# A change to a kernel

A Trainium2 kernel in raw Bass. Each change is traced through the code before it is run; then its result is given, and at the end why.

## The inputs

From the reference program:

~~~python
kernel_name = 'mk_perceiver_d2_seqx_r4_3e1d93'
~~~

The reference program's inputs, by name, type and shape:

~~~text
x: float32 [2, 64, 1024]
ctx_4096: float32 [2, 1024, 1024]
L0_xattn_x1_scale: float32 [1]
L0_xattn_x1_zp: float32 [1]
L0_xattn_x2_scale: float32 [1]
L0_xattn_x2_zp: float32 [1]
L0_attn_W_in: float32 [4096, 1024]
L0_attn_conv_w: float32 [2048, 4]
L0_attn_conv_b: float32 [2048]
L0_attn_Wx: float32 [96, 2048]
L0_attn_dt_ln_w: float32 [64]
L0_attn_b_ln_w: float32 [16]
L0_attn_c_ln_w: float32 [16]
L0_attn_Wdt: float32 [2048, 64]
L0_attn_dt_bias: float32 [2048]
L0_attn_A: float32 [2048, 16]
L0_attn_D_param: float32 [2048]
L0_attn_W_out: float32 [1024, 2048]
L0_ffn_W_base: float32 [1024, 1024]
L0_ffn_b_base: float32 [1024]
L0_ffn_W_router: float32 [8, 1024]
L0_ffn_A: float32 [8, 16, 1024]
L0_ffn_B: float32 [8, 1024, 16]
L1_xattn_Wq: float32 [1024, 1024]
L1_xattn_bq: float32 [1024]
L1_xattn_Wk: float32 [1024, 1024]
L1_xattn_bk: float32 [1024]
L1_attn_Wq: float32 [1024, 1024]
L1_attn_Wk: float32 [1024, 256]
L1_attn_Wv: float32 [1024, 256]
L1_attn_Wo: float32 [1024, 1024]
L1_ffn_up: float32 [16, 64, 256]
L1_ffn_down: float32 [16, 256, 64]
L1_ffn_perm: int32 [1024]
~~~

## The kernel

This version passes the check below. Parts that the changes do not touch are left out, as marked.

~~~python
from contextlib import ExitStack
import concourse.bass as bass
from concourse import mybir
ALU = mybir.AluOpType
ACT = mybir.ActivationFunctionType
AX = mybir.AxisListType.X
F32 = mybir.dt.float32
BF16 = mybir.dt.bfloat16
F32R = mybir.dt.float32r
I32 = mybir.dt.int32
U8 = mybir.dt.uint8
P = 128
B, L = 2, 64
D = 1024
KT = D // P
UK = 4
UN = 512
UNIT = UK * UN
SPARE = 2
SLOTS = 7
LN_EPS = 1e-5
DI = 2048
DT = DI // P
NS = 16
R = 64
CK = 4
NB = 2 * DI // UN
SSM = R + 2 * NS
RMS_EPS = 1e-6
GD = UN // P
NG = DT // GD
HN = NS // 2
STEPS = 2 * DT
DIRECT = 1
STATES = 4
QUAD = 4
U_SPLIT = (2, 3, 4)
Z_AT = (2, 6)
DU_AT = (4, 10, 16)
GATE_AT = (8, 13, 19, 30)
GATE_TILE_AT = (2, 4, 6, 8, 10, 12, 14, 16, 18, 20, 21, 22, 24, 25, 26, 27)
GATE_HALF = 2
NE, RANK = 8, 16
LORA_SCALE = 2.0
XSCALE = 1.0 / 32.0
H, HKV, DH = 32, 8, 32
GQ = H // HKV
ASCALE = float(DH) ** -0.5
MH, MD, MM = 16, 64, 256
QMID = 128.0
# ... lines 51 to 64 left out
def perceiver(nc, dram, out):
# ... lines 66 to 71 left out
    with ExitStack() as stack:
        def sb(name, shape, dtype=F32):
            return stack.enter_context(nc.sbuf_tensor(name, shape, dtype))
        def sem(name):
            return stack.enter_context(nc.semaphore(name))
# ... lines 77 to 82 left out
        with nc.sbuf_tensor("arena_halves", [P, 24576], F32R) as arena_r:
            pass
        arena = sb("arena", [P, 24576])
        with nc.sbuf_tensor("rounded", [P, 4 * DI], F32R) as rounded:
# ... lines 87 to 89 left out
        psum = stack.enter_context(nc.psum_tensor("psum", [P, 8, 512], F32))
        def carve(tile, start, *dims):
            size = 1
            for d in dims:
                size *= d
            ap = tile[:, start:start + size]
            if len(dims) == 2:
                ap = ap.rearrange("p (a b) -> p a b", a=dims[0])
            if len(dims) == 3:
                ap = ap.rearrange("p (a b c) -> p a b c", a=dims[0], b=dims[1])
            return ap
# ... lines 101 to 151 left out
        uT = arena[:, 0:DT * B * (L + 3)].rearrange("p (k b t) -> p k b t", k=DT, b=B)
        zbuf = carve(arena, 0, NG, UN)
        uc = carve(arena, 2144, DT, P)
        delta = carve(arena, 4192, DT, P)
# ... lines 156 to 295 left out
        reduced = sem("reduced")
        yg_ready = sem("yg_ready")
        sg_high_ready = sem("sg_high_ready")
        sg_low_ready = sem("sg_low_ready")
# ... lines 300 to 366 left out
        def uses(*signals, split=False):
            nonlocal middle
            for signal in signals:
                if signal is None:
                    middle += 1
                    signal = (unit_used, middle)
                if split:
                    split_units.append(len(last_use))
                    split_done.append(signal)
                    signal = (unit_low, len(split_done))
                last_use.append(signal)
# ... lines 378 to 405 left out
        def place(n):
            if slot_of[n] > SLOTS:
                return ring_spare[:, slot_of[n] - SLOTS - 1, :]
            return ring_more if slot_of[n] == SLOTS else ring[:, slot_of[n], :]
        def before(n):
            return max(m for m in range(n) if slot_of[m] == slot_of[n])
        def slot(n):
            return place(n).rearrange("p (k n) -> p k n", k=UK)
        def arrived(eng, n):
            if n in spare:
                eng.wait_ge(unit_in[SLOTS + 1], 16 * SPARE)
            else:
                eng.wait_ge(unit_in[slot_of[n]], 16 * slot_of[:n + 1].count(slot_of[n]))
        def code_parts(n):
            return (slice(0, UNIT // 2), slice(UNIT // 2, UNIT)) if n == 7 else (slice(0, UNIT),)
        def proj_bank(j):
            return j % 3 if j <= NG else 4
        def turn_bank(j):
            return 3 + j % 2 if j < NG else 5
        def z_bank(g):
            return 6 + g if g < 2 else 5
        def input_bank(s, b):
            return 2 * (s % 2) + b
        def y_bank(q):
            return 6 + q % 2
        def rows_of(b):
            return slice(L * b, L * b + L)
        def wide(ap, count):
            n = ap.shape[1]
            return ap.rearrange("p (u n) -> p u n", u=1).to_broadcast([P, count, n])
        def along(ap, count):
            n = ap.shape[1]
            return ap.rearrange("p (n u) -> p n u", u=1).to_broadcast([P, n, count])
# ... lines 439 to 466 left out
        def _(pool):
# ... lines 468 to 475 left out
            def rstd_of(n):
                pool.wait_ge(var_ready, n + 1)
                pool.tensor_tensor(rstd[:, n:n + 1], var_eps, minus_half[:, 0:1], ALU.pow).then_inc(rstd_ready, 1)
# ... lines 479 to 484 left out
            def q(ins):
                q_steps[0] += 1
                ins.then_inc(q_step, 1)
                pool.wait_ge(q_step, q_steps[0])
# ... lines 489 to 505 left out
            def time_by_u(g):
                pool.wait_ge(delta_ready, g + 1)
                v = slice(GD * g, GD * g + GD)
                pool.tensor_tensor(zbuf[:, g, :].rearrange("p (k t) -> p k t", k=GD), delta[:, v, :], uc[:, v, :],
                                   ALU.mult).then_inc(du_ready, 1)
            def gate_y(q):
                pool.wait_ge(y_skipped, q + 1)
                v = slice(2 * q, 2 * q + 2)
                pool.tensor_tensor(sg[:, v, :], sg[:, v, :], uc[:, v, :], ALU.mult).then_inc(yg_ready, 1)
            for s in range(STEPS - DIRECT):
                pool.wait_ge(scan_done, s + 1)
# ... lines 517 to 536 left out
            rstd_of(4)
            for r in range(GQ):
                pool.wait_ge(hmax_ready, r + 1)
                v = aprob[:, r, :, :]
                pool.tensor_tensor(v, v, along(hmax[:, r, :], L), ALU.subtract).then_inc(as_ready, 1)
            rstd_of(5)
        @block.scalar
        def _(act):
            steps = [0]
            def step(ins):
                steps[0] += 1
                ins.then_inc(act_step, 1)
                act.wait_ge(act_step, steps[0])
            act.dma_start(quant, dram["quant"].to_broadcast([P, 4])).then_inc(quant_in, 16)
            act.dma_start(tri, dram["tri"]).then_inc(tri_in, 16)
            act.wait_ge(const_ready, 3)
            step(act.activation(const_warm, const_warm, ACT.Identity))
            act.wait_ge(scales_ready, 1)
            for n in range(8):
                if n == 2:
                    act.wait_ge(q1_ready, 1)
                    act.activation(codes_junk, h[:, :], ACT.Copy, accum_out=q_sum).then_inc(q_summed, 1)
                arrived(act, n)
                if n >= 2:
                    act.wait_ge(ctx_coded, n - 1)
                for cols in code_parts(n):
                    act.activation(ctx_code[:, n % 2, cols], ring[:, slot_of[n], cols], ACT.Identity, bias=quant[:, 3:4],
                                   scale=qrec[:, 1:2]).then_inc(ctx_scaled, 1)
            def left_high(turned, count):
                for half in range(2):
                    act.wait_ge(turned, count + half - 1)
                    v = slice(4 * half, 4 * half + 4)
                    act.activation(split[:, 0, v, :], psum[:, 6 + half, :], ACT.Copy).then_inc(hs_high, 1)
            act.wait_ge(hT_psum, 1)
            act.activation(hT[:, 0:4, :], psum[:, 6, :], ACT.Copy).then_inc(hT_lo, 1)
            act.wait_ge(hT_lo, 1)
            act.activation(split[:, 0, 0:4, :], hT[:, 0:4, :], ACT.Copy).then_inc(u_left_high, 1)
            act.wait_ge(hT_hi, 1)
            act.activation(split[:, 0, 4:8, :], hT[:, 4:8, :], ACT.Copy).then_inc(u_left_high, 1)
            def u_high(m):
                n = first["w_in"] + U_SPLIT[m]
                arrived(act, n)
                act.activation(u_halves[m][:, 0, :, :], slot(n), ACT.Copy).then_inc(u_unit_high, 1)
            u_high(0)
            u_high(1)
            def proj_copy(j):
                act.wait_ge(proj_psum, j + 1)
                if j >= 3:
                    act.wait_ge(projT_psum, j - 2)
                if j == 0:
                    act.wait_ge(rstd_ready, 2)
                act.activation(proj[:, j % 3, :], psum[:, proj_bank(j), :], ACT.Copy, scale=rstd[:, 1:2]).then_inc(proj_sb, 1)
            def half_tanh(n):
                act.wait_ge(conv_half, n + 1)
                if n >= 2:
                    act.wait_ge(gated, n - 1)
                v = uc[:, GD * n:GD * n + GD, :].rearrange("p k t -> p (k t)")
                act.activation(tanh[:, n % 2, :], v, ACT.Tanh).then_inc(tanh_ready, 1)
            def gate_tanh(q):
                act.wait_ge(projT_psum, NG + q + 1)
                act.wait_ge(gated, NG + q - 1)
                act.activation(tanh[:, q % 2, :], psum[:, turn_bank(NG + q), :], ACT.Tanh, scale=0.5).then_inc(tanh_ready, 1)
            def softplus_exp(g):
                act.wait_ge(z_psum, g + 1)
                v = delta[:, GD * g:GD * g + GD, :]
                act.activation(v, psum[:, z_bank(g), :].rearrange("p (k t) -> p k t", k=GD), ACT.Abs).then_inc(z_abs, 1)
                act.wait_ge(z_abs, g + 1)
                act.activation(v, v, ACT.Exp, scale=-1.0).then_inc(z_exp, 1)
            def softplus_log(g):
                act.wait_ge(z_exp, g + 1)
                v = delta[:, GD * g:GD * g + GD, :]
                act.activation(v, v, ACT.Ln, bias=1.0).then_inc(softlog, 1)
            def du_copy(g):
                act.wait_ge(duT_psum, g + 1)
                act.activation(du[:, UN * g:UN * g + UN], psum[:, 5, :], ACT.Copy).then_inc(du_copied, 1)
            def c_copy(c):
                act.wait_ge(c_psum, 2)
                act.activation(cwide[:, UN * c:UN * c + UN], psum[:, c, :], ACT.Copy).then_inc(c_ready, 1)
            def last_tap(g):
                act.wait_ge(projT_read, g + 1)
                for k in range(GD * g, GD * g + GD):
                    last = act.activation(uc[:, k, :].rearrange("p (b t) -> p b t", b=B), uT[:, k, :, CK - 1:], ACT.Identity,
                                          bias=conv_b[:, k:k + 1], scale=conv_w[:, k, CK - 1:CK])
                last.then_inc(first_tap, 1)
            proj_copy(0)
            u_high(2)
            last_tap(0)
            for j in range(1, 3):
                proj_copy(j)
                half_tanh(j - 1)
                last_tap(j)
            proj_copy(3)
            half_tanh(2)
            half_tanh(3)
            proj_copy(4)
            act.wait_ge(dtT_psum, 1)
            act.wait_ge(const_ready, 5)
            act.activation(dtT[0:R, :], psum[0:R, 5, 128:256], ACT.Copy).then_inc(dtT_ready, 1)
            act.preload_act_table_set("natural_log_exp_and_others")
            def decay(s, between=None):
                k = s // 2
                act.wait_ge(delta_ready, k // GD + 1)
                if s == 0:
                    act.wait_ge(edge_zero, 2)
                if s >= 3:
                    act.wait_ge(scan_done, s - 2)
                for n in range(HN):
                    if n == HN // 2 and between:
                        between()
                    to = dA[:, s % 3, :].rearrange("p (b n t) -> p b n t", b=B, n=HN)[:, :, n, 1:]
                    of = delta[:, k, :].rearrange("p (b t) -> p b t", b=B)[:, :, 1:]
                    state_no = HN * (s % 2) + n
                    last = act.activation(to, of, ACT.Exp, scale=a_par[:, k, state_no:state_no + 1])
                last.then_inc(dA_ready, 1)
            softplus_exp(0)
            softplus_log(0)
            softplus_exp(1)
            decay(0, lambda: du_copy(0))
            c_copy(3)
            decay(1)
            proj_copy(5)
            softplus_log(1)
            decay(2)
            def gated_high(g):
                act.wait_ge(yg_ready, 2 * g + 2)
                v = slice(GD * g, GD * g + GD)
                act.activation(sg_high[:, v, :], sg[:, v, :], ACT.Copy).then_inc(sg_high_ready, 1)
            def high(m):
                arrived(act, split_units[m])
                if m >= 3:
                    act.wait_ge(*split_done[m - 3])
                if m % 3 == 2 and split_units[m - 3] < spare[0] < split_units[m]:
                    act.wait_ge(*last_use[spare[-1]])
                act.activation(unit_halves[m % 3][:, 0, :, :], slot(split_units[m]), ACT.Copy).then_inc(unit_high, 1)
            for s in range(3, STEPS):
                decay(s)
                if s - 1 in Z_AT:
                    softplus_exp(2 + Z_AT.index(s - 1))
                    softplus_log(2 + Z_AT.index(s - 1))
                if s - 1 in DU_AT:
                    du_copy(DU_AT.index(s - 1) + 1)
                if s == 17:
                    proj_copy(6)
                if s - 1 in GATE_AT:
                    gate_tanh(GATE_AT.index(s - 1))
                if s == 29:
                    proj_copy(7)
                if s == 30:
                    gated_high(GATE_HALF)
                if s == 26:
                    act.wait_ge(du_copied, NG)
                    act.dma_start(lora_b, dram["lora_b"]).then_inc(rank_in, 16)
                    act.dma_start(w_ar, dram["w_ar"]).then_inc(rank_in, 16)
                    act.dma_start(b_base, dram["b_base"].to_broadcast([P, D])).then_inc(bias_in, 16)
                    act.dma_start(bq, dram["bq"].to_broadcast([P, D])).then_inc(bias_in, 16)
                    act.dma_start(bk, dram["bk"].to_broadcast([P, D])).then_inc(bias_in, 16)
            high(0)
            act.wait_ge(gated, NB)
            act.dma_start(permi, dram["perm_row"].to_broadcast([P, D])).then_inc(perm_in, 16)
            act.dma_start(perm_coli, dram["perm_col"]).then_inc(perm_in, 16)
            act.wait_ge(dbu_ready, STEPS)
            act.wait_ge(reduced, STEPS - STATES + 1)
            high(1)
            gated_high(3)
            for m in range(2, 7):
                high(m)
            left_high(hT_psum, 4)
            for half in range(2):
                act.wait_ge(hs_low, half + 1)
                act.activation(hT[:, 4 * half:4 * half + 4, :], psum[:, 6 + half, :], ACT.Copy).then_inc(hT_sum, 1)
            high(7)
            high(8)
            act.wait_ge(exp_bias, 1)
            act.activation(gate, logit, ACT.Exp, bias=top).then_inc(exp_ready, 1)
            act.wait_ge(gT_psum, 1)
            act.activation(lora_gT, psum[:, 5, 0:P], ACT.Copy).then_inc(gT_ready, 1)
            high(9)
            high(10)
            left_high(hT_psum, 6)
            high(11)
            high(12)
            def query_high(half):
                act.wait_ge(xqT_psum, half + 1)
                act.activation(xq_split[:, 0, 4 * half:4 * half + 4, :], psum[:, 4 + half, :], ACT.Copy).then_inc(xs_high, 1)
            query_high(0)
            high(13)
            high(14)
            query_high(1)
            high(15)
            act.wait_ge(xk_psum, 1)
            act.activation(xk[:, 0:UN], psum[:, 2, :], ACT.Copy).then_inc(xk_lo, 1)
            act.wait_ge(xkT_psum, 1)
            act.activation(xkT[:, 0:4, :], psum[:, 6, :], ACT.Copy).then_inc(xkT_lo, 1)
            act.wait_ge(exp_bias, 2)
            for nh in range(2):
                act.activation(prob[:, nh * UN:nh * UN + UN], psum[:, nh, :], ACT.Exp, bias=sbias, scale=XSCALE,
                               accum_out=ssum2[:, nh:nh + 1]).then_inc(prob_ready, 1)
            act.wait_ge(probT_psum, 1)
            act.activation(probT[:, 0:4, :], psum[:, 4, :], ACT.Copy).then_inc(probT_lo, 1)
            high(16)
            high(17)
            left_high(hT_psum, 8)
            high(18)
            high(19)
            high(20)
            act.wait_ge(krot_ready, 1)
            act.wait_ge(rstd_ready, 5)
            for r in range(GQ):
                last = act.activation(krep[:, :, r, :], krot.rearrange("p (g d) -> p g d", g=HKV), ACT.Copy, scale=rstd[:, 4:5])
            last.then_inc(krep_ready, 1)
            for b in range(B):
                rows = slice(L * b, L * b + L)
                to = vdup[rows, b, :].rearrange("p (h d) -> p h d", h=HKV)
                act.activation(to[:, :, 0:DH], psum[rows, 0, 256:512].rearrange("p (h d) -> p h d", h=HKV),
                               ACT.Copy, scale=rstd[rows, 4:5]).then_inc(v_ready, 1)
            high(21)
            for n in range(2):
                act.wait_ge(akT_psum, n + 1)
                act.activation(akT[:, 4 * n:4 * n + 4, :], psum[:, 4 + n, :], ACT.Copy).then_inc(akT_ready, 1)
            for n in range(2):
                high(22 + n)
                act.wait_ge(aqT_psum, n + 1)
                act.activation(aqT[:, 4 * n:4 * n + 4, :], psum[:, 6 - 2 * n, :], ACT.Copy).then_inc(aqT_ready, 1)
            for r in range(GQ):
                act.wait_ge(as_ready, r + 1)
                act.activation(aprob[:, r, :, :], aprob[:, r, :, :], ACT.Exp).then_inc(ap_ready, 1)
                if r % 2:
                    act.wait_ge(apT_psum, r)
                    act.activation(aprobT[:, 4 * r - 4:4 * r, :], psum[:, 3 + r, :], ACT.Copy).then_inc(apT_even, 1)
            high(24)
            left_high(attnT_psum, 2)
            high(25)
            left_high(hT_psum, 10)
            act.preload_act_table_set("gelu_and_others")
            act.wait_ge(g_psum, 1)
            act.wait_ge(rstd_ready, 6)
            act.activation(picked[:, 0:UN], psum[:, 4, :], ACT.Copy, scale=rstd[:, 5:6]).then_inc(picked_lo, 1)
            act.wait_ge(gT_turned, 1)
            act.activation(gT[:, 0:4, :], psum[:, 6, :], ACT.Copy).then_inc(g_lo, 1)
            for q in range(4):
                for r in range(2):
                    act.wait_ge(up_psum, q + 1)
                    to = hidden[:, 4 * q + r:4 * q + r + 3:2, :, :]
                    act.activation(to, psum[:, 4 * r + q, :].rearrange("p (h m t) -> p h m t", h=2, m=2),
                                   ACT.Gelu).then_inc(hidden_ready, 1)
            act.wait_ge(down_psum, 1)
            act.activation(split[:, 0, 0:4, :], psum[:, 0, :], ACT.Copy).then_inc(o_high, 1)
        @block.tensor
        def _(pe):
            def transpose4(bank, tile, first_col, signal):
                for k in range(4):
                    c = first_col + P * k
                    last = pe.transpose(psum[:, bank, P * k:P * k + P], tile[:, c:c + P], ident[:, :])
                last.then_inc(signal, 1)
            def idle_products(bank, count):
                for _ in range(count):
                    pe.matmul(psum[:, bank, 0:P], ident[:, :], ident[:, :], start=True, stop=True)
            pe.wait_ge(const_ready, 3)
            for half in range(2):
                pe.wait_ge(q1_ready, 1)
                transpose4(6 + half, h, UN * half, q1_psum)
            pe.wait_ge(q1T_ready, 2)
            for nh in range(2):
                for kh in range(2):
                    for b in range(B):
                        u = 4 * nh + 2 * kh + b
                        pe.wait_ge(ctx_coded, u + 1)
                        rows = slice(L * b, L * b + L)
                        for k in range(UK):
                            if u == 7 and k == UK // 2:
                                pe.wait_ge(ctx_coded, 9)
                            right = q2[:, u, UN * k:UN * k + UN]
                            at = dict(start=(kh == 0 and k == 0), stop=(kh == 1 and k == UK - 1))
                            if u < 7 or k < UK // 2:
                                pe.matmul(psum[rows, nh, :], q1T[:, UK * kh + k, rows], right, **at)
                            last = pe.matmul(psum[rows, 2 + nh, :], ones64, right, **at)
                last.then_inc(q_done, 1)
            for k in range(UK // 2, UK):
                last = pe.matmul(psum[L:P, 1, :], q1T[:, UK + k, L:P], q2[:, 7, UN * k:UN * k + UN], start=False,
                                 stop=(k == UK - 1))
            last.then_inc(q_done, 1)
            def split_products(bank, left, m, k0, start, stop, signal, hook=None, fresh=None):
                if fresh:
                    pe.wait_ge(fresh[0], fresh[2])
                pe.wait_ge(unit_low, m + 1)
                unit = unit_halves[m % 3]
                for k in range(UK):
                    for w in range(2):
                        pe.matmul(psum[:, bank, :], left(0, k0 + k), unit[:, w, k, :], start=(start and k == 0 and w == 0),
                                  stop=False)
                if fresh:
                    pe.wait_ge(fresh[1], fresh[2])
                if hook:
# ... lines 830 to 834 left out
            def left_half(a, k):
                return split[:, a, k, :]
            def transpose_h(n):
                for half in range(2):
                    pe.wait_ge(h_ready, 2 * n + half + 1)
                    transpose4(6 + half, h, UN * half, hT_psum)
            idle_products(4, 5)
            transpose_h(1)
            def turn(j):
                pe.wait_ge(proj_sb, j + 1)
                if j >= 2 and j < NG:
                    pe.wait_ge(projT_read, j - 1)
                if j == NG:
                    pe.wait_ge(delta_ready, 4)
                if j > NG:
                    pe.wait_ge(du_copied, min(j - NG + 2, NG))
                if j == NB - 1:
                    pe.wait_ge(gated, NB - 1)
                transpose4(turn_bank(j), proj[:, j % 3, :], 0, projT_psum)
            w_in = first["w_in"]
            def w_in_product(j, k):
                u = 2 * j + k // UK
                if k == 0 and j >= 3:
                    pe.wait_ge(*((proj_sb, j - 2) if j <= NG else (proj_sb, j) if j > NG + 1 else (projT_read, NG)))
                at = dict(start=(k == 0), stop=(k == KT - 1))
                if u in U_SPLIT:
# ... lines 861 to 876 left out
                if k % UK == UK - 1:
                    last.then_inc(proj_psum if k == KT - 1 else unit_used, 1)
            gate_tiles = iter([(j, k) for j in range(NG, NB) for k in range(KT)])
            def gate_products(count):
                for _ in range(count):
                    w_in_product(*next(gate_tiles))
            def small_projection(g):
                if g == 0:
                    pe.wait_ge(mamba_in, 48)
                pe.wait_ge(gated, g + 1)
                for k in range(GD * g, GD * g + GD):
                    last = pe.matmul(psum[:, 5, 0:SSM], uc[:, k, :], wxT[:, k, :], start=(k == 0), stop=(k == DT - 1))
                if g == NG - 1:
                    last.then_inc(ssm_psum, 1)
            def time_steps(g):
                if g == 0:
                    pe.wait_ge(const_ready, 5)
                    pe.wait_ge(dtT_ready, 1)
                if g >= 2:
                    pe.wait_ge(du_copied, g - 1)
                for k in range(GD * g, GD * g + GD):
                    last = pe.matmul(psum[:, z_bank(g), P * (k % GD):P * (k % GD) + P], wdtT[0:R + 1, P * k:P * k + P],
                                     dtT[0:R + 1, :], start=True, stop=True)
                last.then_inc(z_psum, 1)
            def turn_dt():
                pe.wait_ge(ssm_normed, 1)
                pe.transpose(psum[0:R, 5, 128:256], ssm[:, 0:R], ident[:, :]).then_inc(dtT_psum, 1)
            def spread_c(half):
                if half == 0:
                    pe.wait_ge(cdiag_ready, 1)
                    pe.wait_ge(proj_sb, NG + 1)
                for b in range(B):
                    last = pe.matmul(psum[:, 2 * half + b, :], half_ones[rows_of(b), :],
                                     cdiag[rows_of(b), HN * half:HN * half + HN, :], start=True, stop=True)
                last.then_inc(c_psum, 1)
            def turn_du(g):
                pe.wait_ge(du_ready, g + 1)
                if g == 0:
                    pe.wait_ge(ssm_sum, 1)
                if g == 1:
                    pe.wait_ge(delta_ready, 3)
                if g >= 2:
                    pe.wait_ge(gated, NG + g - 1)
                transpose4(5, zbuf[:, g, :], 0, duT_psum)
            def scan_input(s):
# ... lines 922 to 937 left out
                last.then_inc(dbu_ready, 1)
            for j in range(NG):
                for k in range(KT):
                    if j and k == 2:
# ... lines 942 to 978 left out
            def fold_y(q):
                pe.wait_ge(y_copied, q + 1)
                for n in range(2 * B):
                    of = UN * (q % 2) + P * n
                    last = pe.matmul(psum[:, y_bank(q), L * n:L * n + L], h[:, of:of + P], ident2, start=True, stop=True)
                last.then_inc(y_folded, 1)
            for s in range(2, STEPS):
# ... lines 986 to 988 left out
                if s in DU_AT:
                    turn_du(DU_AT.index(s) + 1)
                if s in GATE_AT:
                    turn(NG + GATE_AT.index(s))
                if s in GATE_TILE_AT:
                    gate_products(1)
# ... lines 995 to 998 left out
            def output(nh, k):
                u = first["w_out"] + nh + 2 * (k // GD)
                if k % GD == 0:
                    arrived(pe, u)
                if k == 0:
                    pe.wait_ge(gated, NB)
                last = pe.matmul(psum[:, 4 + nh, :], sg[:, k, :], slot(u)[:, k % GD, :], start=(k == 0), stop=False)
                if k % GD == GD - 1:
                    last.then_inc(unit_used, 1)
# ... lines 1008 to 1022 left out
            for nh in range(2):
                for g in range(GATE_HALF, NG):
                    pe.wait_ge(sg_low_ready, g - GATE_HALF + 1)
                    split_products(4 + nh, lambda a, k: (sg_low if a else sg_high)[:, k, :], 2 * nh + g - GATE_HALF, GD * g,
                                   False, g == NG - 1, y_psum if g == NG - 1 else unit_used)
            idle_products(6, 4)
            transpose_h(2)
# ... lines 1030 to 1036 left out
            def experts(nh):
                pe.matmul(psum[:, nh, :], lora_gT, lora_b[:, UN * nh:UN * nh + UN], start=False, stop=True).then_inc(base_psum, 1)
            def first_experts():
                pe.wait_ge(g_ready, 1)
                pe.transpose(psum[:, 5, 0:P], lora_g.rearrange("p e r -> p (e r)"), ident[:, :]).then_inc(gT_psum, 1)
                pe.wait_ge(gT_ready, 1)
                experts(0)
# ... lines 1044 to 1048 left out
            def query_half(a, k):
                return xq_split[:, a, k, :]
# ... lines 1051 to 1066 left out
            def batched(bank, left, u0, kh, signal):
                arrived(pe, u0)
                arrived(pe, u0 + 1)
                for k in range(UK):
                    for b in range(B):
                        last = pe.matmul(psum[L * b:L * b + L, bank, :], left[:, UK * kh + k, L * b:L * b + L],
                                         slot(u0 + b)[:, k, :], start=(kh == 0 and k == 0), stop=(kh == 1 and k == UK - 1))
                last.then_inc(signal if kh else unit_used, 1)
# ... lines 1075 to 1105 left out
            def scores(r, half):
                for j in range(4 * half, 4 * half + 4):
                    for b in range(B):
                        rows = slice(DH * r, DH * r + DH)
                        cols = slice(L * b, L * b + L)
                        last = pe.matmul(psum[cols, r, L * j:L * j + L], aqT[rows, j, cols], akT[rows, j, cols],
                                         start=True, stop=True, tile_position=(DH * r, L * b))
                if half:
                    last.then_inc(as_psum, 1)
# ... lines 1115 to 1125 left out
            def turn_prob(r):
                pe.wait_ge(ap_ready, r + 1)
                transpose4(4 + r, flat[:, r, :], 0, apT_psum)
# ... lines 1129 to 1159 left out
            def second_half():
                pe.wait_ge(attn_ready, 2)
                transpose4(7, attn, UN, attnT_psum)
# ... lines 1163 to 1214 left out
        def _(dve):
            steps = [0]
            def step(ins):
                steps[0] += 1
                ins.then_inc(dve_step, 1)
                dve.wait_ge(dve_step, steps[0])
            def halves(nh):
                return slice(UN * nh, UN * nh + UN)
            def statistics(nh):
                dve.bn_stats(stats[:, nh, :], x[:, halves(nh)]).then_inc(stats_ready, 1)
            def norm(n):
                dve.wait_ge(stats_ready, 2 * n + 2)
                step(dve.bn_aggr(mv, stats.rearrange("p a b -> p (a b)")))
                dve.tensor_scalar(var_eps, mv[:, 1:2], LN_EPS, None, ALU.add).then_inc(var_ready, 1)
                dve.wait_ge(rstd_ready, n + 1)
                for nh in range(2):
                    dve.tensor_scalar(h[:, halves(nh)], x[:, halves(nh)], mv[:, 0:1], rstd[:, 0:1], ALU.subtract,
                                      ALU.mult).then_inc(h_ready, 1)
            updates = [0]
            def add_to_x(nh, bank, factor=1.0):
                dve.scalar_tensor_tensor(out=x[:, halves(nh)], in0=psum[:, bank, :], scalar=factor, in1=x[:, halves(nh)],
                                         op0=ALU.mult, op1=ALU.add, accum_out=x_sum[:, nh:nh + 1]).then_inc(x_ready, 1)
                updates[0] += 1
                dve.wait_ge(x_ready, updates[0])
            def center():
                step(dve.tensor_scalar(mean, x_sum[:, 0:1], x_sum[:, 1:2], 1.0 / D, ALU.add, ALU.mult))
                for nh in range(2):
                    dve.tensor_scalar(h[:, halves(nh)], x[:, halves(nh)], mean, None, ALU.subtract).then_inc(h_ready, 1)
            def variance(n):
                statistics(0)
                statistics(1)
                dve.wait_ge(stats_ready, 2 * n + 2)
                step(dve.bn_aggr(mv, stats.rearrange("p a b -> p (a b)")))
                dve.tensor_scalar(var_eps, mv[:, 1:2], LN_EPS, None, ALU.add).then_inc(var_ready, 1)
# ... lines 1249 to 1258 left out
            def code(n):
                for part, cols in enumerate(code_parts(n)):
                    dve.wait_ge(ctx_scaled, n + part + 1)
                    dve.tensor_scalar(q2[:, n, cols], ctx_code[:, n % 2, cols], QMID, None, ALU.subtract).then_inc(ctx_coded, 1)
# ... lines 1263 to 1267 left out
            def context_offset(nh):
                dve.wait_ge(q_done, nh + 1)
                step(dve.scalar_tensor_tensor(out=x[:, halves(nh)], in0=psum[:, 2 + nh, :], scalar=q_col, in1=x[:, halves(nh)],
                                              op0=ALU.mult, op1=ALU.add))
# ... lines 1272 to 1274 left out
            dve.wait_ge(x_offset, 1)
            context_offset(0)
            code(5)
            add_to_x(0, 0, q_s12)
            code(6)
            code(7)
            context_offset(1)
            dve.wait_ge(q_done, 3)
            add_to_x(1, 1, q_s12)
            center()
            def left_low(count):
                for half in range(2):
                    v = slice(4 * half, 4 * half + 4)
                    dve.wait_ge(hs_high, count + half - 1)
                    dve.tensor_tensor(split[:, 1, v, :], psum[:, 6 + half, :].rearrange("p (k t) -> p k t", k=4),
                                      split[:, 0, v, :].bitcast(F32), ALU.subtract).then_inc(hs_low, 1)
            dve.wait_ge(hT_psum, 2)
            dve.tensor_copy(hT[:, 4:8, :], psum[:, 7, :]).then_inc(hT_hi, 1)
            variance(1)
            dve.wait_ge(hT_hi, 1)
            for half in range(2):
                v = slice(4 * half, 4 * half + 4)
                dve.wait_ge(u_left_high, half + 1)
                dve.tensor_tensor(split[:, 1, v, :], hT[:, v, :], split[:, 0, v, :].bitcast(F32),
                                  ALU.subtract).then_inc(u_left_low, 1)
            def u_low(m):
                dve.wait_ge(u_unit_high, m + 1)
                dve.tensor_tensor(u_halves[m][:, 1, :, :], slot(first["w_in"] + U_SPLIT[m]),
                                  u_halves[m][:, 0, :, :].bitcast(F32), ALU.subtract).then_inc(u_unit_low, 1)
            u_low(0)
            u_low(1)
            dve.wait_ge(chan_in, 32)
            dve.wait_ge(edge_zero, 1)
            def conv_in(g):
                dve.wait_ge(projT_psum, g + 1)
                dve.tensor_copy(uT[:, GD * g:GD * g + GD, :, CK - 1:],
                                psum[:, turn_bank(g), :].rearrange("p (k b t) -> p k b t", k=GD, b=B)).then_inc(projT_read, 1)
            def conv(g):
                dve.wait_ge(projT_read, g + 1)
                if g < NG - 1:
                    dve.wait_ge(first_tap, g + 1)
                else:
                    for k in range(GD * g, GD * g + GD):
                        last = dve.tensor_scalar(uc[:, k, :].rearrange("p (b t) -> p b t", b=B), uT[:, k, :, CK - 1:],
                                                 conv_w[:, k, CK - 1:CK], conv_b[:, k:k + 1], ALU.mult, ALU.add)
                    step(last)
                for j in range(CK - 1):
                    for k in range(GD * g, GD * g + GD):
                        to = uc[:, k, :].rearrange("p (b t) -> p b t", b=B)
                        last = dve.scalar_tensor_tensor(out=to, in0=uT[:, k, :, j:j + L], scalar=conv_w[:, k, j:j + 1], in1=to,
                                                        op0=ALU.mult, op1=ALU.add)
                    if j < CK - 2:
                        step(last)
                last.then_inc(conv_half, 1)
            def silu(n):
                dve.wait_ge(tanh_ready, n + 1)
                if n < NG:
                    to = uc[:, GD * n:GD * n + GD, :].rearrange("p k t -> p (k t)")
                    of = to
                else:
                    to = sg[:, GD * (n - NG):GD * (n - NG) + GD, :].rearrange("p k t -> p (k t)")
                    of = psum[:, turn_bank(n), :]
                dve.scalar_tensor_tensor(out=to, in0=tanh[:, n % 2, :], scalar=1.0, in1=of, op0=ALU.add,
                                         op1=ALU.mult).then_inc(gated, 1)
            step(dve.tensor_scalar(small[:, 320:416], small[:, 320:416], 0.5, None, ALU.mult))
            conv_in(0)
            u_low(2)
            conv(0)
            conv_in(1)
            silu(0)
            conv(1)
            conv_in(2)
            silu(1)
            conv(2)
            conv_in(3)
            silu(2)
            conv(3)
            silu(3)
            dve.wait_ge(ssm_psum, 1)
            step(dve.tensor_copy(ssm, psum[:, 5, 0:SSM]))
            parts = [(0, R), (R, R + NS), (R + NS, SSM)]
            for i, (a, c) in enumerate(parts):
                step(dve.tensor_tensor_reduce(out=rms_junk[:, 0:c - a], in0=ssm[:, a:c], in1=ssm[:, a:c], scale=1.0, scalar=0.0,
                                              op0=ALU.mult, op1=ALU.add, accum_out=rms_sum[:, i:i + 1]))
            for i, (a, c) in enumerate(parts):
                last = dve.tensor_scalar(rms_var[:, i:i + 1], rms_sum[:, i:i + 1], 1.0 / (c - a), RMS_EPS, ALU.mult, ALU.add)
            last.then_inc(ssm_sum, 1)
            dve.wait_ge(ssm_inv, 1)
            for i, (a, c) in enumerate(parts):
                dve.scalar_tensor_tensor(out=ssm[:, a:c], in0=ssm[:, a:c], scalar=rms_inv[:, i:i + 1], in1=rms_w[:, a:c],
                                         op0=ALU.mult, op1=ALU.mult).then_inc(ssm_normed, 1)
            dve.wait_ge(ssm_normed, 3)
            dve.wait_ge(const_ready, 6)
            dve.tensor_tensor(bdiag, wide(ident2, NS), along(ssm[:, R:R + NS], L), ALU.mult).then_inc(bdiag_ready, 1)
            def softplus_out(g):
                dve.wait_ge(softlog, g + 1)
                v = delta[:, GD * g:GD * g + GD, :].rearrange("p k t -> p (k t)")
                dve.scalar_tensor_tensor(out=v, in0=psum[:, z_bank(g), :], scalar=0.0, in1=v, op0=ALU.max,
                                         op1=ALU.add).then_inc(delta_ready, 1)
            def c_rest_copy(c):
                dve.wait_ge(c_psum, c // 2 + 1)
                dve.tensor_copy(cwide[:, UN * c:UN * c + UN], psum[:, c, :]).then_inc(c_rest, 1)
            softplus_out(0)
            dve.wait_ge(delta_ready, 1)
            dve.tensor_tensor(zbuf[:, 0, :].rearrange("p (k t) -> p k t", k=GD), delta[:, 0:GD, :], uc[:, 0:GD, :],
                              ALU.mult).then_inc(du_ready, 1)
            c_rest_copy(0)
            c_rest_copy(1)
            c_rest_copy(2)
            def scan(s):
                dve.wait_ge(dA_ready, s + 1)
                dve.wait_ge(dbu_ready, s + 1)
                if s >= STATES:
                    dve.wait_ge(reduced, s - STATES + 1)
                p = input_bank(s, 0)
                dve.tensor_tensor_scan(state[s % STATES], dA[:, s % 3, :], psum[:, p:p + 2, :].rearrange("p a b -> p (a b)"),
                                       0.0, ALU.mult, ALU.add).then_inc(scan_done, 1)
            def times_c(s):
                dve.wait_ge(scan_done, s + 1)
                c = cwide[:, HN * P * (s % 2):HN * P * (s % 2) + HN * P]
                dve.tensor_tensor(state[s % STATES], state[s % STATES], c, ALU.mult).then_inc(dve_prod, 1)
            def copy_y(q):
                dve.wait_ge(reduced, QUAD * (q + 1))
                if q >= 2:
                    dve.wait_ge(y_folded, q - 1)
                dve.tensor_copy(h[:, UN * (q % 2):UN * (q % 2) + UN], psum[:, y_bank(q), :]).then_inc(y_copied, 1)
            def skip_y(q):
                dve.wait_ge(y_folded, q + 1)
                for k in range(2 * q, 2 * q + 2):
                    cols = slice(P * (k % 2), P * (k % 2) + P)
                    last = dve.scalar_tensor_tensor(out=uc[:, k, :], in0=uc[:, k, :], scalar=d_par[:, k:k + 1],
                                                    in1=psum[:, y_bank(q), cols], op0=ALU.mult, op1=ALU.add)
                last.then_inc(y_skipped, 1)
            def gate_y(q):
                dve.wait_ge(y_skipped, q + 1)
                v = slice(2 * q, 2 * q + 2)
                dve.tensor_tensor(sg[:, v, :], sg[:, v, :], uc[:, v, :], ALU.mult).then_inc(yg_ready, 1)
            def gated_low(g):
                dve.wait_ge(sg_high_ready, g - GATE_HALF + 1)
                v = slice(GD * g, GD * g + GD)
                dve.tensor_tensor(sg_low[:, v, :], sg[:, v, :], sg_high[:, v, :].bitcast(F32), ALU.subtract).then_inc(
                    sg_low_ready, 1)
            for s in range(STEPS):
                scan(s)
                if s >= STEPS - DIRECT:
                    times_c(s)
                if s == 1:
                    softplus_out(1)
                if s in Z_AT:
                    softplus_out(2 + Z_AT.index(s))
                if s in GATE_AT:
                    silu(NG + GATE_AT.index(s))
                if s % QUAD == 3 and s >= 7:
                    copy_y(s // QUAD - 1)
                if s % QUAD == 1 and s >= 9:
                    skip_y(s // QUAD - 2)
            def low(m):
                dve.wait_ge(unit_high, m + 1)
                unit = unit_halves[m % 3]
                dve.tensor_tensor(unit[:, 1, :, :], slot(split_units[m]), unit[:, 0, :, :].bitcast(F32),
                                  ALU.subtract).then_inc(unit_low, 1)
            def low_part(m, part):
                dve.wait_ge(unit_high, m + 1)
                unit = unit_halves[m % 3]
                v = slice(2 * part, 2 * part + 2)
                last = dve.tensor_tensor(unit[:, 1, v, :], slot(split_units[m])[:, v, :], unit[:, 0, v, :].bitcast(F32),
                                         ALU.subtract)
                if part:
                    last.then_inc(unit_low, 1)
            skip_y(STEPS // QUAD - 2)
            gate_y(STEPS // QUAD - 2)
            gated_low(GATE_HALF)
            copy_y(STEPS // QUAD - 1)
            low(0)
            skip_y(STEPS // QUAD - 1)
            gate_y(STEPS // QUAD - 1)
            low(1)
            gated_low(3)
            low(2)
            low(3)
            low(4)
            dve.wait_ge(y_psum, 1)
            add_to_x(0, 4)
            dve.wait_ge(y_psum, 2)
            add_to_x(1, 5)
            center()
            low_part(5, 0)
            left_low(2)
            low_part(5, 1)
            variance(2)
            low(6)
            low(7)
            dve.wait_ge(bias_in, 48)
            for nh in range(2):
                dve.tensor_tensor(x[:, halves(nh)], x[:, halves(nh)], b_base[:, halves(nh)], ALU.add).then_inc(biased, 1)
            dve.wait_ge(tri_in, 16)
            dve.wait_ge(ar_psum, 1)
            ranks = NE * RANK
            dve.wait_ge(rstd_ready, 3)
            step(dve.tensor_scalar(logit, psum[:, 4, ranks:ranks + NE], rstd[:, 2:3], None, ALU.mult))
            step(dve.tensor_reduce(top, logit, AX, ALU.max))
            dve.tensor_scalar(top, top, -1.0, None, ALU.mult).then_inc(exp_bias, 1)
            step(dve.tensor_tensor(above, wide(logit, NE), along(logit, NE), ALU.is_gt))
            step(dve.tensor_tensor(ties, wide(logit, NE), along(logit, NE), ALU.is_equal))
            step(dve.tensor_tensor(ties, ties, tri, ALU.mult))
            step(dve.tensor_tensor(above, above, ties, ALU.add))
            step(dve.tensor_reduce(rank, above, AX, ALU.add))
            dve.wait_ge(exp_ready, 1)
            step(dve.scalar_tensor_tensor(out=gate, in0=rank, scalar=1.5, in1=gate, op0=ALU.is_lt, op1=ALU.mult))
            step(dve.tensor_reduce(den, gate, AX, ALU.add))
            step(dve.reciprocal(den_inv, den))
            step(dve.tensor_scalar(gate, gate, den_inv, LORA_SCALE, ALU.mult, ALU.mult))
            dve.tensor_tensor(lora_g, psum[:, 4, 0:ranks].rearrange("p (e r) -> p e r", e=NE), along(gate, RANK),
                              ALU.mult).then_inc(g_ready, 1)
            low(8)
            dve.wait_ge(biased, 2)
            for nh in range(2):
                dve.wait_ge(base_psum, nh + 1)
                add_to_x(nh, nh, rstd[:, 2:3])
            center()
            low_part(9, 0)
            left_low(4)
            low_part(9, 1)
            variance(3)
            low(10)
            low(11)
            def query(nh):
                dve.wait_ge(xq_psum, nh + 1)
                if nh == 0:
                    dve.wait_ge(rstd_ready, 4)
                dve.scalar_tensor_tensor(out=xq[:, halves(nh)], in0=psum[:, nh, :], scalar=rstd[:, 3:4], in1=bq[:, halves(nh)],
                                         op0=ALU.mult, op1=ALU.add).then_inc(xq_ready, 1)
            def query_low(half):
                dve.wait_ge(xs_high, half + 1)
                v = slice(4 * half, 4 * half + 4)
                dve.tensor_tensor(xq_split[:, 1, v, :], psum[:, 4 + half, :].rearrange("p (k t) -> p k t", k=4),
                                  xq_split[:, 0, v, :].bitcast(F32), ALU.subtract).then_inc(xs_low, 1)
            query(0)
            low(12)
            query_low(0)
            query(1)
            low(13)
            low(14)
            query_low(1)
            low(15)
            dve.wait_ge(xk_psum, 2)
            dve.tensor_copy(xk[:, halves(1)], psum[:, 3, :]).then_inc(xk_hi, 1)
            dve.wait_ge(xkT_psum, 2)
            dve.tensor_copy(xkT[:, 4:8, :], psum[:, 7, :]).then_inc(xkT_hi, 1)
            step(dve.tensor_tensor_reduce(out=junk, in0=xq, in1=bk, scale=1.0, scalar=0.0, op0=ALU.mult, op1=ALU.add,
                                          accum_out=qbias))
            dve.wait_ge(perm_f, 3)
            dve.wait_ge(tables_in, 16)
            for k in range(KT):
                dve.tensor_scalar(onehot[:, k, :], perm_row, row_no[:, k:k + 1], None, ALU.is_equal).then_inc(pick_ready, 1)
            for nh in range(2):
                dve.wait_ge(score_psum, nh + 1)
                step(dve.tensor_reduce(smax2[:, nh:nh + 1], psum[:, nh, :], AX, ALU.max))
            step(dve.tensor_reduce(smax, smax2, AX, ALU.max))
            step(dve.tensor_scalar(smax, smax, qbias, -XSCALE, ALU.add, ALU.mult))
            dve.scalar_tensor_tensor(out=sbias, in0=qbias, scalar=XSCALE, in1=smax, op0=ALU.mult, op1=ALU.add).then_inc(exp_bias, 1)
            dve.wait_ge(probT_psum, 2)
            dve.tensor_copy(probT[:, 4:8, :], psum[:, 5, :]).then_inc(probT_hi, 1)
            step(dve.tensor_reduce(ssum, ssum2, AX, ALU.add))
            step(dve.reciprocal(sinv, ssum))
            for nh in range(2):
                if nh == 0:
                    low(16)
                dve.wait_ge(xatt_psum, nh + 1)
                add_to_x(nh, 2 + nh, sinv)
            center()
            low_part(17, 0)
            left_low(6)
            low_part(17, 1)
            variance(4)
            low(18)
            step(dve.memset(vdup.rearrange("p b (h d) -> p (b h) d", d=DH + 1)[:, :, DH:], 1.0))
            dve.tensor_copy(hmax.rearrange("p a b -> p (a b)")[:, 0:1], sinv).then_inc(v_ready, 1)
            def rotate(source, heads, to, signal):
                v = source.rearrange("p (h d) -> p h d", h=heads)
                c = rope_c[:, 0:heads * DH].rearrange("p (h d) -> p h d", h=heads)
                s = rope_s[:, 0:heads * DH].rearrange("p (h d) -> p h d", h=heads)
                hd = DH // 2
                dve.tensor_tensor(c, v, wide(cosf, heads), ALU.mult)
                dve.tensor_tensor(s[:, :, 0:hd], v[:, :, hd:], wide(sinf[:, 0:hd], heads), ALU.mult)
                step(dve.tensor_tensor(s[:, :, hd:], v[:, :, 0:hd], wide(sinf[:, hd:], heads), ALU.mult))
                dve.tensor_tensor(to.rearrange("p (h d) -> p h d", h=heads), c, s, ALU.add).then_inc(signal, 1)
            low(19)
            dve.wait_ge(tables_in, 16)
            dve.wait_ge(kv_psum, 1)
            rotate(psum[:, 0, 0:HKV * DH], HKV, krot, krot_ready)
            dve.wait_ge(krot_ready, 1)
            for n in range(2):
                if n:
                    low(21)
                    low(22)
                else:
                    low(20)
                dve.wait_ge(aq_psum, n + 1)
                if n:
                    dve.wait_ge(qrot_ready, 1)
                rotate(psum[:, 7 if n else 1, :], H // 2, qrot[:, halves(n)], qrot_ready)
            low(23)
            dve.wait_ge(rstd_ready, 5)
            step(dve.tensor_scalar(a_scale, rstd[:, 4:5], ASCALE, None, ALU.mult))
            for r in range(GQ):
                dve.wait_ge(as_psum, r + 1)
                v = aprob[:, r, :, :]
                step(dve.scalar_tensor_tensor(out=v, in0=psum[:, r, :].rearrange("p (j s) -> p j s", j=HKV), scalar=a_scale,
                                              in1=wide(mask, HKV), op0=ALU.mult, op1=ALU.add))
                dve.tensor_reduce(hmax[:, r, :], v, AX, ALU.max).then_inc(hmax_ready, 1)
            def prob_copy(r):
                dve.wait_ge(apT_psum, r + 1)
                dve.tensor_copy(aprobT[:, 4 * r:4 * r + 4, :], psum[:, 4 + r, :]).then_inc(apT_odd, 1)
            def divide(hi):
                dve.wait_ge(pv_psum, hi + 1)
                for odd in range(2):
                    q = 2 * odd + hi
                    o = psum[:, q, 0:HKV * (DH + 1)].rearrange("p (n d) -> p n d", n=HKV)
                    inv = oinv[:, q, :]
                    step(dve.reciprocal(inv.rearrange("p (n u) -> p n u", u=1), o[:, :, DH:]))
                    for a in range(2):
                        to = attn.rearrange("p (r j d) -> p r j d", r=GQ, j=HKV)[:, 2 * hi + a, odd::2, :]
                        last = dve.tensor_tensor(to, o[:, 4 * a:4 * a + 4, 0:DH], along(inv[:, 4 * a:4 * a + 4], DH), ALU.mult)
                last.then_inc(attn_ready, 1)
            def attn_low(half):
                v = slice(4 * half, 4 * half + 4)
                dve.wait_ge(hs_high, 7 + half)
                dve.tensor_tensor(split[:, 1, v, :], psum[:, 6 + half, :].rearrange("p (k t) -> p k t", k=4),
                                  split[:, 0, v, :].bitcast(F32), ALU.subtract).then_inc(hs_low, 1)
# ... lines 1605 to 1625 left out
            def split_half(half, bank, high, low):
                v = slice(4 * half, 4 * half + 4)
                if half:
                    dve.tensor_copy(split[:, 0, v, :], psum[:, bank, :]).then_inc(high, 1)
                dve.wait_ge(high, half + 1)
                dve.tensor_tensor(split[:, 1, v, :], psum[:, bank, :].rearrange("p (k t) -> p k t", k=4),
                                  split[:, 0, v, :].bitcast(F32), ALU.subtract).then_inc(low, 1)
# ... lines 1633 to 1639 left out
def kernel(**inputs):
# ... lines 1641 to 1644 left out
    def blocks(w):
        k, n = w.shape
        w = w.reshape(k // (UK * P), UK, P, n // UN, UN).transpose(3, 0, 2, 1, 4)
        return w.reshape(-1, P, UNIT)
    def tiles(w):
        return w.reshape(w.shape[0] // P, P, -1).transpose(1, 0, 2)
    def both(w0, w1):
        return np.stack([blocks(w0), blocks(w1)], 1).reshape(-1, P, UNIT)
# ... lines 1653 to 1698 left out
    dram = {name: nc.dram_tensor(f"in_{name}", a.shape, mybir.dt.from_np(a.dtype), kind="ExternalInput").ap()
            for name, a in arrays.items()}
    out = nc.dram_tensor("out", (P, D), F32, kind="ExternalOutput").ap()
# ... lines 1702 to 1705 left out
~~~

## The check

Each version is built for the chip and then run in the instruction-level simulator with its race detector on. The run must end, and the outputs must be finite and agree with the reference within bounds. A version can fail by a data race, a semaphore race, a deadlock, NaN or inf, wrong values, a read of memory that it has not written, or a refusal by the build. The simulator fills memory that was never written with NaN and refuses most reads of bytes that still belong to an earlier tile.

## Change 1, to the kernel above

~~~diff
--- before.py
+++ after.py
@@ -669,6 +669,8 @@
                     act.wait_ge(*last_use[spare[-1]])
                 act.activation(unit_halves[m % 3][:, 0, :, :], slot(split_units[m]), ACT.Copy).then_inc(unit_high, 1)
             for s in range(3, STEPS):
+                if s - 1 == GATE_AT[-1]:
+                    gate_tanh(NG - 1)
                 decay(s)
                 if s - 1 in Z_AT:
                     softplus_exp(2 + Z_AT.index(s - 1))
@@ -677,12 +679,10 @@
                     du_copy(DU_AT.index(s - 1) + 1)
                 if s == 17:
                     proj_copy(6)
-                if s - 1 in GATE_AT:
+                if s - 1 in GATE_AT[:-1]:
                     gate_tanh(GATE_AT.index(s - 1))
                 if s == 29:
                     proj_copy(7)
-                if s == 30:
-                    gated_high(GATE_HALF)
                 if s == 26:
                     act.wait_ge(du_copied, NG)
                     act.dma_start(lora_b, dram["lora_b"]).then_inc(rank_in, 16)
@@ -691,6 +691,7 @@
                     act.dma_start(bq, dram["bq"].to_broadcast([P, D])).then_inc(bias_in, 16)
                     act.dma_start(bk, dram["bk"].to_broadcast([P, D])).then_inc(bias_in, 16)
             high(0)
+            gated_high(GATE_HALF)
             act.wait_ge(gated, NB)
             act.dma_start(permi, dram["perm_row"].to_broadcast([P, D])).then_inc(perm_in, 16)
             act.dma_start(perm_coli, dram["perm_col"]).then_inc(perm_in, 16)
@@ -1443,9 +1444,9 @@
                     last.then_inc(unit_low, 1)
             skip_y(STEPS // QUAD - 2)
             gate_y(STEPS // QUAD - 2)
-            gated_low(GATE_HALF)
             copy_y(STEPS // QUAD - 1)
             low(0)
+            gated_low(GATE_HALF)
             skip_y(STEPS // QUAD - 1)
             gate_y(STEPS // QUAD - 1)
             low(1)
~~~

### Trace

1. The diff, hunk by hunk.
 - ACT loop head: at s-1 == GATE_AT[-1] a `gate_tanh(NG - 1)` is added before `decay(s)`. It touches tanh slot 1, a turn bank, and tanh_ready.
 - ACT loop body: gate_tanh is limited to GATE_AT[:-1], and `gated_high(GATE_HALF)` at s == 30 is removed (sg, sg_high, wait on yg_ready, increment of sg_high_ready).
 - ACT after the loop: `gated_high(GATE_HALF)` is added after `high(0)`.
 - DVE tail: `gated_low(GATE_HALF)` moves from before `copy_y(7)` to after `low(0)`.

2. Constants: DT = 16, STEPS = 32, NG = 4, NB = 8, QUAD = 4, GATE_AT = (8,13,19,30). The added call fires at s = 31 with q = 3. The old list fires at s = 9, 14, 20 with q = 0, 1, 2. Each of the four halves is still issued once.

3. Can gate_tanh(3) before decay(31) deadlock? It waits for projT_psum >= 8 and gated >= 6. The eighth projT_psum comes from `turn(7)`, at PE s = 30. That needs proj_sb 8 (`proj_copy(7)`, ACT s = 29), du_copied 4 (ACT s = 17) and gated 7 (silu(6), DVE s = 19). None needs decay(31). scan_input is partly left out, but printed input_bank alternates by s % 2, so step 30 reuses the banks of scan 28. The printed lines show no cycle.

4. Is the tanh slot free? q = 3 writes tanh[:,1], last read by silu(5), whose increment makes gated 6. The wait covers that. The slot's next reader is silu(7) at DVE s = 30, waiting for tanh_ready 8. It now gets this before scan(31), while `turn_bank(7)` = 5 has its data through projT_psum. Closed.

5. Does the DVE move block anything? Order is now skip_y(6), gate_y(6), copy_y(7), low(0), gated_low(2). low(0) needs unit_high 1 from `high(0)`, which ACT issues before gated_high(2). gated_low(2) needs sg_high_ready 1. PE waits on both sg_low_ready and unit_low before consuming the pair, so their swapped order loses no edge. No cycle in the printed lines.

6. What does the moved gated_high(2) wait on? `act.wait_ge(yg_ready, 2 * g + 2)` gives yg_ready >= 6, and it reads sg[:, 8:12], written by gate_y(4) and gate_y(5). Both Pool and DVE define gate_y, each incrementing yg_ready. DVE calls it for 32//4-2 = 6 and for 7. A total of 8 at gated_high(3) leaves q = 0..5 to Pool. So count 6 means gate_y(5) only if DVE's gate_y(6) cannot have incremented yet.

7. What held that before? ACT passed yg_ready >= 6 at s = 30, then issued decay(31). scan(31) waits for dA_ready 32, and DVE gate_y(6) comes after scan(31). The chain was Pool gate_y(5), ACT wait, decay(31), scan(31), DVE gate_y(6), so the sixth increment could only be Pool's.

8. What holds it now? decay(31) no longer follows a yg_ready wait, and gated_high(2) is after decay(31) and high(0). DVE gate_y(6) waits on y_skipped 7, hence y_folded 7, hence y_copied 7. copy_y(6), at DVE s = 31, needs reduced >= 28, and scan(31) also needs reduced >= 28: products of steps 0..27. Pool gate_y(5) needs y_skipped 6, from skip_y(5) at DVE s = 29, after scan(29). It is therefore not implied by reduced 28.

9. Could the count be met wrongly? Pool having done q = 0..4 gives 5; DVE gate_y(6) adds one for 6. ACT would then read sg[:, 10:12] before Pool's multiply for q = 5. Pool and DVE queues have independent order, as the Trainium skill's architecture page says of engines, with semaphores the only link. `act.wait_ge(gated, NB)` follows and concerns silu, not Pool.

10. Could an unseen edge close it? Pool's loop lines with gate_y(5), and PE's lines placing fold_y(6) against late state sums (state_sum left out), are not printed. If fold_y(6) followed a state sum of a Pool product issued after gate_y(5), the order would survive. No printed line gives that.

11. Does high(0) lose cover? It now runs without the yg_ready 6 wait ahead of it, yet still after decay(31) and gate_tanh(3). The definition of unit_halves is left out; no printed conflict appears.

12. Weighing: deadlock and tanh reuse close. The remaining fault is yg_ready >= 6, now open to increments from two engines, with the accompanying unordered sg access as its consequence. The semaphore ambiguity is met first. The forecast is a semaphore race, with some room for an unseen PE edge.

Verdict before the run: it fails with a semaphore race (chance of passing: 30 in 100).

### Result

The version failed with a semaphore race.

~~~text
SemaphoreRace: DVE (I-3138) increments semaphore 190:yg_ready from 6 to 7 and is not ordered after Activation (I-817)'s wait for it >= 6, which can be met by Pool (I-325) (incremented it to 6) and also by this update: on hardware the wait may pass after either.
~~~

## Trying a fix

Steps 6 to 9 found this: Activation's wait for yg_ready >= 6 is in the moved `gated_high(GATE_HALF)`, Pool's 6 is `gate_y(5)`, and DVE's 6 to 7 is `gate_y(6)`. Only the wait must return before `decay(31)`; the copy can stay late. The wait for 8 counts every increment.

~~~diff
--- before.py
+++ after.py
@@ -672,4 +672,5 @@
                 if s - 1 == GATE_AT[-1]:
                     gate_tanh(NG - 1)
+                    act.wait_ge(yg_ready, 2 * GATE_HALF + 2)
                 decay(s)
                 if s - 1 in Z_AT:
~~~

The early wait puts Pool's sixth increment before `decay(31)`, `scan(31)` and DVE's `gate_y(6)`. The later wait inside `gated_high` is then safe, because DVE's increment follows the six it counts. `high(0)` regains its old cover too. `gate_y(5)` never needed `decay(31)` in the passing kernel, so no cycle appears. The remaining risk is a left-out line that relied on the early `sg_high` copy, which looks small. Chance of passing: 88 in 100.

The patched version passed the check.

The pass confirms the cause: with the count of six awaited before `decay(31)`, no race is reported. The patched version was not run on a chip. It cures the fault and keeps the copy late, but orders more than needed: `decay(31)` and `scan(31)` again wait for Pool's `gate_y(5)`, as in the passing kernel, though only DVE's `gate_y(6)` has to follow it. A wait for yg_ready >= 6 on DVE just before `gate_y(6)` would order only that increment and what follows it on DVE after the six. The "old cover" of `high(0)` was not tested alone.

## Why change 1 failed

In the passing kernel the count of six was protected by the wait at s == 30: `decay(31)`, `scan(31)` and DVE's `gate_y(6)` all came after it.

The deciding rule is settled for a wait on at least a count: an uncounted increment is safe if it is ordered after the wait, or after the increments that the wait counted. Here it was ordered after neither. The Trainium skill's architecture overview adds that engines run in parallel and synchronize only through semaphores. A chip could be harmed: ACT could copy `sg[:, 10:12]` before Pool's multiply.

The trace in hindsight. The forecast was right and so was its cause; steps 6 to 9 decided it.

Step 2 is false in "The old list fires at s = 9, 14, 20": the full `GATE_AT` fires at 9, 14, 20 and 31; the three belong to `GATE_AT[:-1]`. The total of four halves stands.

Step 10 rested on left-out Pool and PE lines. The result settles that no unseen edge orders DVE's increment after the ACT wait or after the increments it counts, Pool's sixth among them. Step 3 leaned partly on the unprinted scan_input; the message names no deadlock, and the patched version ran to its end with `gate_tanh(3)` still before `decay(31)`. Step 12 named the `sg` access as a consequence; the wait added in the patched version removes it too.

To carry over. When a wait on a semaphore that two engines increment is moved later on its queue, check whether its old place held back the second engine's increment, and whether another mix of increments can now meet the threshold.
